# A change to a kernel

A Trainium2 kernel in raw Bass. Each change is traced through the code before it is run; then its result is given, and at the end why.

## The inputs

From the reference program:

~~~python
kernel_name = 'mk_sandwich_d1_jaxref_r8_5b6e8d'
~~~

The reference program's inputs, by name, type and shape:

~~~text
L0_attn_x: float32 [1, 2048, 128]
L0_attn_W_DQ: float32 [128, 32]
L0_attn_W_UQ: float32 [32, 128]
L0_attn_W_QR: float32 [32, 64]
L0_attn_W_DKV: float32 [128, 32]
L0_attn_W_UK: float32 [32, 128]
L0_attn_W_UV: float32 [32, 128]
L0_attn_W_KR: float32 [128, 4]
L0_attn_W_O: float32 [128, 128]
L0_ffn_w1_w: float32 [512, 128]
L0_ffn_w1_s: float32 [512]
L0_ffn_w2_w: float32 [512, 128]
L0_ffn_w2_s: float32 [512]
L0_ffn_h1_w: float32 [512, 512]
L0_ffn_h1_s: float32 [512]
L0_ffn_h2_w: float32 [512, 512]
L0_ffn_h2_s: float32 [512]
L0_ffn_w3_w: float32 [128, 512]
L0_ffn_w3_s: float32 [128]
~~~

## The kernel

This version passes the check below. Parts that the changes do not touch are left out, as marked.

~~~python
from contextlib import ExitStack
import numpy as np
import concourse.bass as bass
from concourse import mybir
F32 = mybir.dt.float32
F32R = mybir.dt.float32r
BF16 = mybir.dt.bfloat16
ALU = mybir.AluOpType
ACT = mybir.ActivationFunctionType
S = 2048
D = 128
H, DH, DR = 16, 8, 4
DQK = DH + DR
LAT = 32
HID = 512
MB = HID // 128
TILE = 512
NT = S // TILE
NB = TILE // 128
KB = S // 128
NQ = H // 4
PARTS = 3
ROWS = PARTS * PARTS * DQK
VW = DH + 1
EPS = 1e-5
SCALE = 1.0 / float(np.sqrt(np.float32(DQK)))
HI = float(np.exp(80.0 * SCALE))
LO = float(np.exp(-80.0 * SCALE))
PBUF = 4
SLOTS = 3
def steps():
    return [(t, kb, max(0, kb - NB * t) * 128) for t in range(NT) for kb in range(NB * (t + 1))]
STEPS = steps()
NSTEP = len(STEPS)
LAST = [NB * (t + 1) * (t + 2) // 2 for t in range(NT)]
EDGE = 7
EVACUATE, TURN, NORMALISE = 1, 3, 3
LAG = 2
SLOT = [h % SLOTS for h in range(2 * NSTEP)]
SLOT_USED = [max(u for u in range(h - 2 * NSTEP, h) if SLOT[u % (2 * NSTEP)] == SLOT[h]) + 1 for h in range(2 * NSTEP)]
LO_STEPS = (28, 30, 32)
LO_PIECES = len(LO_STEPS) * (NQ - 1)
LO_COLS = -(-(3 + 2 * MB) * HID // (LO_PIECES * 128)) * 128
LNB = 4
LN2_ORDER = [("att", 0), ("ffn", 0), ("att", 1), ("att", 2), ("ffn", 1), ("ffn", 2), ("att", 3), ("ffn", 3)]
LN2_NTH = {what: NT + n for n, what in enumerate(LN2_ORDER)}
LN2_SLOT = {what: (NT + n) % LNB for n, what in enumerate(LN2_ORDER)}
FFN_PLAN = [("h1", 1, 0), ("h1", 2, 0), ("h1", 3, 0), ("gate", 0, 1), ("up", 0, 1), ("gate", 1, 1), ("up", 1, 1), ("h2", 0, 0),
            ("gate", 2, 1), ("up", 2, 1), ("h2", 1, 0), ("gate", 3, 1), ("up", 3, 1), ("h2", 2, 0), ("h2", 3, 0),
            ("h1", 0, 1), ("down", 0, 0)]
FF_BANKS = 6
# ... lines 52 to 64 left out
AT, TOTAL = ffn_counts()
def build(nc, x, wdown, wup, table, ident, mask, wo, w12, h12, w3, scales, out):
    with ExitStack() as ctx:
        def sb(name, shape, dt=F32, stack=ctx):
            return stack.enter_context(nc.sbuf_tensor(name, shape, dt))
        def sem(name):
            return ctx.enter_context(nc.semaphore(name))
# ... lines 72 to 83 left out
        stat = sb("stat", [128, LNB, NB, 6])
        mv = sb("mv", [128, LNB, NB, 2])
        var_eps = sb("var_eps", [128, LNB, NB])
        rstd = sb("rstd", [128, LNB, NB])
        neg_half = sb("neg_half", [128, NB])
        lo_max = sb("lo_max", [128, LO_PIECES])
# ... lines 90 to 97 left out
        split.close()
        x1 = sb("x1", [128, KB, D])
        yb = sb("yb", [128, 2, NB, D])
        attnT = sb("attnT", [128, TILE])
        xn2 = sb("xn2", [128, 2, NB, D])
        xTh = sb("xTh", [128, S], F32R)
        xTl = sb("xTl", [128, S], F32R)
# ... lines 105 to 107 left out
        o_y = sb("o_y", [128, NB, D])
        att = ExitStack()
        w_raw = sb("w_raw", [128, 2 * MB * HID], stack=att)
        v_all = sb("v_all", [128, KB, NQ, 4 * VW], stack=att)
        v_quad = sb("v_quad", [128, KB, 4, VW], stack=att)
        k_st = sb("k_st", [ROWS, NT, 4 * TILE], BF16, stack=att)
        q_st = sb("q_st", [ROWS, NT, 4 * TILE], BF16, stack=att)
        msk = sb("msk", [128, 128], stack=att)
        zeros = sb("zeros", [128, NB * 4 * VW], stack=att)
        wd_sb = sb("wd_sb", [128, 3 * 128], stack=att)
        up_raw = sb("up_raw", [128, 512], stack=att)
        up_sb = sb("up_sb", [128, 512], F32R, stack=att)
        proj = ExitStack()
        xn = sb("xn", [128, KB, D], stack=proj)
        xnT = sb("xnT", [128, 2, TILE], stack=proj)
        tab = sb("tab", [128, NT, 2, TILE], stack=proj)
        c_sb = [sb(f"c{i}_sb", [128, TILE], F32R, stack=proj) for i in range(2)]
        proj.close()
        p_sb = sb("p_sb", [128, PBUF, 4, TILE], stack=att)
        att.close()
        ffn = ExitStack()
        g_h = [sb(f"g{i}h", [128, MB, TILE], F32R, stack=ffn) for i in range(3)]
        g_l = [sb(f"g{i}l", [128, MB, TILE], F32R, stack=ffn) for i in range(3)]
        g_f = [sb(f"gf{i}", [128, TILE], stack=ffn) for i in range(4)]
        t_f = [sb(f"tf{i}", [128, TILE], stack=ffn) for i in range(2)]
        r_f = [sb(f"rf{i}", [128, TILE], stack=ffn) for i in range(2)]
        u_f = [sb(f"uf{i}", [128, TILE], stack=ffn) for i in range(2)]
        ffn.close()
        ps = ctx.enter_context(nc.psum_tensor("ps", [128, 8, TILE], F32))
        B_TR, B_C, B_RA, B_RB, B_QC, B_KC, B_V = 0, 1, 3, 4, 5, 6, 7
        B_ACC = 6
        B_MID = [7, 6, 6, 6]
        B_FLAG, B_XT, B_YT = 7, 6, 7
        qk_dram = [nc.dram_tensor(f"qk_parts{t}", [2, NQ, PARTS, DQK, 4, TILE], BF16).ap() for t in range(NT)]
        x_in = [sem(f"x_in{t}") for t in range(NT)]
        tab_in = [sem(f"tab_in{t}") for t in range(NT)]
        id_in = sem("id_in")
        wd_in = sem("wd_in")
        up_in = sem("up_in")
        late_in = sem("late_in")
        ffnw_in = [sem(f"ffnw_in{i}") for i in range(2)]
        up_split = sem("up_split")
        ffnw_split = sem("ffnw_split")
        filled = sem("filled")
        stats_done = sem("stats_done")
        stats_seen = sem("stats_seen")
        mv_done = sem("mv_done")
        var_ready = sem("var_ready")
        rstd_ready = sem("rstd_ready")
        scales_ready = sem("scales_ready")
        xn_ready = sem("xn_ready")
        tr_done = sem("tr_done")
        xnT_ready = sem("xnT_ready")
        down_done = sem("down_done")
# ... lines 162 to 173 left out
        q_in = [sem(f"q_in{t}") for t in range(NT)]
        v_in = sem("v_in")
        scores_done = sem("scores_done")
        exp_done = sem("exp_done")
        clip_done = sem("clip_done")
        pv_done = sem("pv_done")
        acc_zero = sem("acc_zero")
        acc_out = sem("acc_out")
        accT_done = sem("accT_done")
        rcp_done = sem("rcp_done")
        attn_done = sem("attn_done")
        lo_step = sem("lo_step")
        flag_mm = sem("flag_mm")
        flag_ready = sem("flag_ready")
        at_done = sem("at_done")
        attnT_ready = sem("attnT_ready")
        wo_done = sem("wo_done")
        y_copied = sem("y_copied")
        ln_sub = sem("ln_sub")
        ln_mul = sem("ln_mul")
        x1_ready = sem("x1_ready")
        xn2_ready = sem("xn2_ready")
        t2_done = sem("t2_done")
        xTh_ready = sem("xTh_ready")
        xTl_ready = sem("xTl_ready")
        ff_mm = sem("ff_mm")
        ff_act = sem("ff_act")
        ff_dve = sem("ff_dve")
        g_low = sem("g_low")
        u_low = sem("u_low")
        uh_ready = sem("uh_ready")
        yT_done = sem("yT_done")
        o_ready = sem("o_ready")
        oy_copied = sem("oy_copied")
        o_out = sem("o_out")
        block = ctx.enter_context(nc.Block())
        DOWNS, UPS = 4, 5
        OUTS = 3 * PARTS
        FILLS = 6
        def run(extra, key):
            for what, *args in extra.get(key, []):
                what(*args)
        def run_between(extra, t, stage, m):
            if isinstance(t, int):
                run(extra, (t, stage, m))
        def ffn_tiles(eng, segment):
            segment(-1, "first", None)
            segment(0, "mid", "first")
            with eng.Fori(1, NT - 1) as t:
                segment(t, "mid", "mid")
            segment(NT - 1, "last", "mid")
        def products(kind):
            return [(pos, stage, m) for pos, (stage, m, _) in enumerate(FFN_PLAN) if (kind, "mm", pos) in AT]
        def base(name, t):
            return 0 if isinstance(t, int) and t < 0 else t * TOTAL["mid", name] + TOTAL["first", name]
        def done(name, t, kind, prev, pos, before=False):
            if not before:
                return base(name, t) + AT[kind, name, pos] if (kind, name, pos) in AT else None
            if prev is None or (prev, name, pos) not in AT:
                return None
            return base(name, t) - (TOTAL[prev, name] - AT[prev, name, pos])
        def gelu_buffer(pos):
            return [p for p, (stage, _, _) in enumerate(FFN_PLAN) if stage in ("h1", "h2")].index(pos) % len(g_f)
        def earlier(stages, pos, step, n_all):
            order = [p for p, (stage, _, _) in enumerate(FFN_PLAN) if stage in stages]
            i = order.index(pos) - step
            return order[i % n_all], i < 0
        def wait(eng, semaphore, value):
            if not isinstance(value, int) or value > 0:
                eng.wait_ge(semaphore, value)
        def quads(eng, step, tail):
            for s in range(EDGE):
                step(0, s)
            with eng.Fori(0, NQ - 1) as q:
                for s in range(EDGE, NSTEP):
                    step(q, s)
                for s in range(EDGE):
                    step(q + 1, s)
            for s in range(EDGE, NSTEP):
                step(NQ - 1, s)
            tail()
        @block.sync
        def _(sp):
            x_t = x.rearrange("o (t n p) d -> t p (o n) d", t=NT, p=128)
            def load_x(t):
                sp.dma_start(x_sb[:, NB * t:NB * (t + 1), :], x_t[t]).then_inc(x_in[t], 16)
            def load_table(t):
                sp.dma_start(tab[:, t, :, :], table[:, :, t * TILE:(t + 1) * TILE].rearrange("g p n -> p g n")).then_inc(tab_in[t], 16)
# ... lines 262 to 274 left out
            def load_q(quad, t):
                src = qk_dram[t][0, bass.ds(quad, 1)].rearrange("o i d h n -> (o i d) (h n)")
                sp.dma_start(q_st[:, t, :], src.unsqueeze(1).to_broadcast([PARTS * DQK, PARTS, 4 * TILE])).then_inc(q_in[t], 16)
            def load_k(quad, t):
                for i in range(PARTS):
                    src = qk_dram[t][1, bass.ds(quad, 1)].rearrange("o j d h n -> (o d) j (h n)")
                    sp.dma_start(k_st[i * PARTS * DQK:(i + 1) * PARTS * DQK, t, :], src).then_inc(k_in[t], 16)
            def load_first(t):
                sp.wait_ge(parts_out[t], 16 * OUTS)
                load_k(0, t)
                load_q(0, t)
            def store_part(t, n, i):
                sp.wait_ge((part0, part1, part2)[i][n], t + 1)
                if n < 2:
                    dst = qk_dram[t][n, :, i, 0:DH]
                else:
                    dst = qk_dram[t][:, :, i, DH:DQK].rearrange("x q d h n -> (x q) d h n")
                sp.dma_start(dst.rearrange("q d h n -> q (d h) n"), parts[n][t % 2][:, i, :]).then_inc(parts_out[t], 16)
# ... lines 293 to 313 left out
            def store(t):
                sp.dma_start(out_t[:, bass.ds(t * NB, NB), :], x1[:, bass.ds(t * NB, NB), :]).then_inc(o_out, 16)
            with sp.Fori(0, NT - 1) as t:
                sp.wait_ge(o_ready, t + 2)
# ... lines 318 to 322 left out
        def _(pool):
# ... lines 324 to 328 left out
            pool.wait_ge(filled, 5)
            def inverse_root(nth, slot):
                pool.wait_ge(var_ready, nth + 1)
                pool.tensor_tensor(rstd[:, slot, :], var_eps[:, slot, :], neg_half[:], ALU.pow).then_inc(rstd_ready, 1)
            def last_part(n, t):
                pool.wait_ge(part1[n], t + 1)
                pool.tensor_tensor(parts[n][t % 2][:, 2, :], resid[n][t % 2][:], parts[n][t % 2][:, 1, :],
                                   ALU.subtract).then_inc(part2[n], 1)
            inverse_root(0, 0)
            inverse_root(1, 1)
            for t in range(NT):
                if t + 2 < NT:
                    inverse_root(t + 2, t + 2)
                pool.wait_ge(rope_mul, t + 1)
                wait(pool, resid0[2], t)
                pool.tensor_tensor(rope[2][:], rope[0][:], rope[1][:], ALU.add).then_inc(rope_done, 1)
                for n in range(3):
                    last_part(n, t)
            def v_stage(quad, c):
                return pool.tensor_tensor(v_quad[:, NB * c:NB * (c + 1), :, :].rearrange("p k h v -> p k (h v)"),
                                          v_all[:, NB * c:NB * (c + 1), bass.ds(quad, 1), :].rearrange("p k o v -> p k (o v)"),
                                          zeros[:].rearrange("p (k v) -> p k v", k=NB), ALU.add)
# ... lines 351 to 356 left out
            pool.wait_ge(ffnw_in[0], 32)
            def hi(dst, src):
                flat = zeros[:, 0:1]
                for _ in range(len(src.shape) - 2):
                    flat = flat.unsqueeze(1)
                pool.tensor_tensor(dst, src, flat.to_broadcast(src.shape), ALU.add).then_inc(ffnw_split, 1)
            hi(w12h[:], raw12)
            hi(w3h[:], raw3)
            pool.wait_ge(ffnw_split, 2)
            pool.tensor_tensor(w12l, raw12, w12h[:].bitcast(F32), ALU.subtract).then_inc(ffnw_split, 1)
            pool.tensor_tensor(w3l, raw3, w3h[:].bitcast(F32), ALU.subtract).then_inc(ffnw_split, 1)
            pool.wait_ge(ffnw_in[1], 16)
            hi(h12h[:], rawh)
            pool.wait_ge(ffnw_split, 5)
            pool.tensor_tensor(h12l, rawh, h12h[:].bitcast(F32), ALU.subtract).then_inc(ffnw_split, 1)
            with pool.Fori(0, NQ - 1) as q:
                for c in range(NT):
                    pool.wait_ge(pv_done, q * NSTEP + (LAST[NT - 2] + NB * (c + 1)))
                    v_stage(q + 1, c).then_inc(v_in, 1)
            def normalised_add(dst, res, src, y, slot, nth, ready):
                pool.tensor_tensor(y, src, mv[:, slot, :, 0:1].to_broadcast([128, NB, D]), ALU.subtract).then_inc(ln_sub, 1)
                pool.wait_ge(ln_sub, nth + 1)
                pool.tensor_tensor(y, y, rstd[:, slot, :].unsqueeze(2).to_broadcast([128, NB, D]), ALU.mult).then_inc(ln_mul, 1)
                pool.wait_ge(ln_mul, nth + 1)
                pool.tensor_tensor(dst, res, y, ALU.add).then_inc(ready, 1)
            def root(what):
                inverse_root(LN2_NTH[what], LN2_SLOT[what])
            def make_x1(t):
                y, blocks = yb[:, t % 2, :, :], slice(NB * t, NB * (t + 1))
                pool.wait_ge(rstd_ready, LN2_NTH["att", t] + 1)
                normalised_add(x1[:, blocks, :], x_sb[:, blocks, :], y, y, LN2_SLOT["att", t], t, x1_ready)
            root(("att", 0))
            make_x1(0)
            root(("ffn", 0))
            root(("att", 1))
            make_x1(1)
            root(("att", 2))
            root(("ffn", 1))
            make_x1(2)
            pool.sem_inc(o_ready, 1)
            between = {(-1, 3): [(root, ("ffn", 2)), (root, ("att", 3))], (0, 1): [(make_x1, 3)], (0, 3): [(root, ("ffn", 3))]}
            def gpsimd_segment(t, kind, prev):
                if prev == "mid":
                    inverse_root(t + (3 * NT - 1), 0)
                    pool.wait_ge(rstd_ready, t + 3 * NT)
                    pool.wait_ge(oy_copied, t)
                    o = x1[:, bass.ds((t - 1) * NB, NB), :]
                    normalised_add(o, o, o_y[:], o_y[:], 0, t + (NT - 1), o_ready)
                for pos, stage, m in products(kind):
                    if stage == "up":
                        pool.wait_ge(uh_ready, done("u", t, kind, prev, pos))
                        pool.tensor_tensor(g_l[0][:, m, :], u_f[m % 2][:], g_h[0][:, m, :].bitcast(F32), ALU.subtract).then_inc(u_low, 1)
                        if isinstance(t, int):
                            run(between, (t, m))
            ffn_tiles(pool, gpsimd_segment)
            inverse_root(4 * NT - 1, 0)
        @block.scalar
        def _(act):
            def rope_part(n, t):
                if n == 0:
                    act.wait_ge(rope_done, t + 1)
                    act.activation(parts[2][t % 2][:, 0, :], rope[2][:], ACT.Copy).then_inc(part0[2], 1)
                else:
                    second_part(2, t)
            def second_part(n, t):
                act.wait_ge(resid0[n], t + 1)
                act.activation(parts[n][t % 2][:, 1, :], resid[n][t % 2][:], ACT.Copy).then_inc(part1[n], 1)
            def copy_xnT(t):
                act.wait_ge(tr_done, t + 1)
                wait(act, down_done, DOWNS * (t - 1))
                act.activation(xnT[:, t % 2, :], ps[:, B_TR, :], ACT.Copy).then_inc(xnT_ready, 1)
            copy_xnT(0)
            for t in range(NT):
                for i in range(2):
                    act.wait_ge(down_done, DOWNS * t + i + 1)
                    wait(act, up_done, UPS * t)
                    act.activation(c_sb[i][:], ps[:, B_C + i, :], ACT.Copy).then_inc(c_hi, 1)
                    if t > 0:
# ... lines 435 to 452 left out
            def exps(q, s):
                t, kb, c0 = STEPS[s]
                wait(act, pv_done, q * NSTEP + (s - PBUF + 1))
                for half in range(2):
                    h = 2 * s + half
                    act.wait_ge(scores_done, q * (2 * NSTEP) + (h + 1))
                    slot = 2 * SLOT[h]
                    act.activation(p_sb[:, s % PBUF, 2 * half:2 * half + 2, c0:], ps[:, slot:slot + 2, c0:],
                                   ACT.Exp, scale=SCALE).then_inc(exp_done, 1)
            quads(act, exps, lambda: None)
            def evacuate_last():
                act.wait_ge(pv_done, NQ * NSTEP)
                act.wait_ge(accT_done, NQ * NT - 1)
                act.activation(acc_sb[:], ps[:, B_ACC + (NT - 1) % 2, :], ACT.Copy).then_inc(acc_out, 1)
            def ffn_input_hi(t):
                act.wait_ge(t2_done, t + 1)
                act.activation(xTh[:, t * TILE:(t + 1) * TILE], ps[:, B_XT, :], ACT.Copy).then_inc(xTh_ready, 1)
            def copy_attnT(t):
                act.wait_ge(at_done, t + 1)
                act.wait_ge(wo_done, t)
                act.activation(attnT[:], ps[:, B_MID[t], :], ACT.Copy).then_inc(attnT_ready, 1)
            between = {(-1, "gate", 0): [(evacuate_last,)], (-1, "gate", 3): [(ffn_input_hi, 1)], (0, "h1", 1): [(copy_attnT, NT - 1)]}
            act.wait_ge(scales_ready, 1)
# ... lines 476 to 503 left out
        def _(dve):
            def stats(src, nth, slot):
                for n in range(NB):
                    i = dve.bn_stats(stat[:, slot, n, :], src(n))
                i.then_inc(stats_done, 1)
                dve.wait_ge(stats_done, nth + 1)
                if not isinstance(nth, int):
                    dve.sem_inc(stats_seen, 1)
                for n in range(NB):
                    i = dve.bn_aggr(mv[:, slot, n, :], stat[:, slot, n, :])
                i.then_inc(mv_done, 1)
                dve.wait_ge(mv_done, nth + 1)
                dve.tensor_scalar(var_eps[:, slot, :], mv[:, slot, :, 1], EPS, None, ALU.add).then_inc(var_ready, 1)
            def apply_x(dst, src, nth, slot):
                dve.wait_ge(rstd_ready, nth + 1)
                for n in range(NB):
                    i = dve.tensor_scalar(dst(n), src(n), mv[:, slot, n, 0:1], rstd[:, slot, n:n + 1], ALU.subtract, ALU.mult)
                return i
            def stats_x(t):
                dve.wait_ge(x_in[t], 16)
                stats(lambda n: x_sb[:, NB * t + n, :], t, t)
            def norm_x(t):
                apply_x(lambda n: xn[:, NB * t + n, :], lambda n: x_sb[:, NB * t + n, :], t, t).then_inc(xn_ready, 1)
            def split_up_weights():
                dve.wait_ge(up_in, 16)
                dve.tensor_copy(up_sb[:], up_raw[:]).then_inc(up_split, 1)
                dve.wait_ge(up_split, 1)
                for g in (1, 3):
                    r = slice(32 * g, 32 * g + 32)
                    dve.tensor_tensor(up_sb[r, :], up_raw[r, :], up_sb[r, :].bitcast(F32), ALU.subtract).then_inc(up_split, 1)
            def residual(n, t):
                dve.wait_ge(part0[n], t + 1)
                wait(dve, part2[n], t - 1)
                src = ps[:, (B_QC, B_KC)[n], :] if n < 2 else rope[2][:]
                dve.tensor_tensor(resid[n][t % 2][:], src, parts[n][t % 2][:, 0, :], ALU.subtract).then_inc(resid0[n], 1)
            stats_x(0)
            stats_x(1)
# ... lines 541 to 543 left out
            for t in range(NT):
                for i in range(2):
                    dve.wait_ge(c_hi, t * 2 + i + 1)
                    dve.tensor_tensor(c_sb[i][64:128, :], ps[64:128, B_C + i, :], c_sb[i][64:128, :].bitcast(F32),
                                      ALU.subtract).then_inc(c_lo, 1)
                if t > 0:
                    residual(2, t - 1)
# ... lines 551 to 554 left out
                dve.wait_ge(up_done, UPS * t + 3)
                wait(dve, rope_done, t)
                dve.tensor_tensor(rope[0][:], ps[:, B_RA, :], tab[:, t, 0, :], ALU.mult)
                dve.tensor_tensor(rope[1][:], ps[:, B_RB, :], tab[:, t, 1, :], ALU.mult).then_inc(rope_mul, 1)
                residual(0, t)
                residual(1, t)
# ... lines 561 to 566 left out
            dve.wait_ge(late_in, 48)
            dve.tensor_scalar(half_sc[:, 0, :], sc_sb[:, 0:MB], 0.5, None, ALU.mult)
            dve.scalar_tensor_tensor(half_sc[:, 1, :], sc_sb[:, 0:MB], 0.5, sc_sb[:, MB:2 * MB], ALU.mult, ALU.mult).then_inc(scales_ready, 1)
            def clip(q, s, half):
                t, kb, c0 = STEPS[s]
# ... lines 572 to 575 left out
                else:
                    d = p[:, :, c0:c0 + 128]
                    i = dve.scalar_tensor_tensor(d, d, LO, msk[:].unsqueeze(1).to_broadcast([128, 2, 128]), ALU.max, ALU.min)
                    if c0 + 128 < TILE:
                        r = p[:, :, c0 + 128:]
                        i = dve.tensor_scalar(r, r, LO, HI, ALU.max, ALU.min)
                i.then_inc(clip_done, 1)
            def evacuate(q, t):
                dve.wait_ge(pv_done, q * NSTEP + LAST[t])
                wait(dve, accT_done, q * NT + t)
                dve.tensor_copy(acc_sb[:], ps[:, B_ACC + t % 2, :]).then_inc(acc_out, 1)
            def normalise(q, t):
                dve.wait_ge(accT_done, q * NT + (t + 1))
                bank = ps[:, B_ACC + t % 2, :].rearrange("p (n h v) -> p n h v", n=NB, h=4)
                dve.reciprocal(rcp[:], bank[:, :, :, DH]).then_inc(rcp_done, 1)
                dve.wait_ge(rcp_done, q * NT + (t + 1))
                dst = attn[:, NB * t:NB * (t + 1), bass.ds(q * (4 * DH), 4 * DH)].rearrange("p n (h v) -> p n h v", h=4)
                dve.tensor_tensor(dst, bank[:, :, :, 0:DH], rcp[:].unsqueeze(3).to_broadcast([128, NB, 4, DH]), ALU.mult).then_inc(attn_done, 1)
            def largest_lo(q, i):
                dve.wait_ge(ffnw_split, 6)
                n = q * len(LO_STEPS) + i
                dve.tensor_reduce(lo_max[:, bass.ds(n, 1)], w_lo[:, bass.ds(n * LO_COLS, LO_COLS)].bitcast(F32), mybir.AxisListType.X,
                                  ALU.max, apply_absolute_value=True).then_inc(lo_step, 1)
            def all_lo():
                dve.wait_ge(lo_step, LO_PIECES)
                dve.tensor_reduce(lo_any[:], lo_max[:], mybir.AxisListType.X, ALU.max).then_inc(lo_step, 1)
            def any_lo():
                dve.wait_ge(lo_step, LO_PIECES + 1)
                dve.tensor_scalar(lo_any[:], lo_any[:], 0.0, None, ALU.is_gt).then_inc(lo_step, 1)
            def copy_attnT(t):
                dve.wait_ge(at_done, t + 1)
                wait(dve, wo_done, t)
                dve.tensor_copy(attnT[:], ps[:, B_MID[t], :]).then_inc(attnT_ready, 1)
            def take_y(t):
                dve.wait_ge(wo_done, t + 1)
                wait(dve, x1_ready, t - 1)
                dve.tensor_copy(yb[:, t % 2, :, :].rearrange("p n d -> p (n d)"), ps[:, B_MID[t], :]).then_inc(y_copied, 1)
                dve.wait_ge(y_copied, t + 1)
                stats(lambda n: yb[:, t % 2, n, :], LN2_NTH["att", t], LN2_SLOT["att", t])
            def stats_ffn(t):
                dve.wait_ge(x1_ready, t + 1)
                stats(lambda n: x1[:, t * NB + n, :], LN2_NTH["ffn", t], LN2_SLOT["ffn", t])
            def norm_ffn(t):
                wait(dve, t2_done, t - 1)
                apply_x(lambda n: xn2[:, t % 2, n, :], lambda n: x1[:, t * NB + n, :], LN2_NTH["ffn", t], LN2_SLOT["ffn", t]).then_inc(xn2_ready, 1)
            def ffn_input(t):
                cols = slice(t * TILE, (t + 1) * TILE)
                dve.wait_ge(t2_done, t + 1)
                if t != 1:
                    dve.tensor_copy(xTh[:, cols], ps[:, B_XT, :]).then_inc(xTh_ready, 1)
                dve.wait_ge(xTh_ready, t + 1)
                dve.tensor_tensor(xTl[:, cols], ps[:, B_XT, :], xTh[:, cols].bitcast(F32), ALU.subtract).then_inc(xTl_ready, 1)
            def copy_flag():
                dve.wait_ge(flag_mm, 1)
                dve.tensor_copy(lo_flag[:], ps[0:1, B_FLAG, 0:1]).then_inc(flag_ready, 1)
            vector_extra = {
                (1, 7): [(all_lo,)], (2, 0): [(any_lo,)], (2, 4): [(copy_flag,)], (2, 6): [(copy_attnT, 0)], (2, 8): [(take_y, 0)],
                (3, 0): [(stats_ffn, 0)], (3, 2): [(norm_ffn, 0)], (3, 5): [(ffn_input, 0)], (3, 6): [(copy_attnT, 1)],
                (3, 8): [(take_y, 1)], (3, 9): [(copy_attnT, 2)], (3, 11): [(take_y, 2)], (3, 13): [(stats_ffn, 1)],
                (3, 15): [(norm_ffn, 1)]}
            def vector_step(q, s):
                t, kb, c0 = STEPS[s]
                for half in range(2):
                    clip(q, s, half)
                if isinstance(q, int) and q == NQ - 1:
                    run(vector_extra, (t, kb))
                elif s in LO_STEPS:
                    largest_lo(q, LO_STEPS.index(s))
                prev = isinstance(q, int) and q == 0
                if s == EVACUATE and not prev:
                    evacuate(q - 1, NT - 1)
                if s == NORMALISE and not prev:
                    normalise(q - 1, NT - 1)
                if t > 0 and kb == EVACUATE:
                    evacuate(q, t - 1)
                if t > 0 and kb == NORMALISE:
                    normalise(q, t - 1)
            quads(dve, vector_step, lambda: None)
            between = {
                (-1, "up", 3): [(normalise, NQ - 1, NT - 1), (ffn_input, 1)],
                (0, "h1", 1): [(stats_ffn, 2)], (0, "h1", 2): [(norm_ffn, 2)], (0, "h1", 3): [(take_y, 3)],
                (0, "up", 1): [(ffn_input, 2)], (0, "up", 3): [(stats_ffn, 3)], (0, "h2", 2): [(norm_ffn, 3)], (0, "down", 0): [(ffn_input, 3)]}
            def output_stats(t):
                dve.wait_ge(yT_done, t + 1)
                dve.wait_ge(o_ready, t + 1)
                if not isinstance(t, int) or t < NT - 1:
                    dve.tensor_copy(o_y[:].rearrange("p n d -> p (n d)"), ps[:, B_YT, :]).then_inc(oy_copied, 1)
                stats(lambda n: ps[:, B_YT, n * D:(n + 1) * D], t + 3 * NT, 0)
            def vector_segment(t, kind, prev):
                for pos, stage, m in products(kind):
                    bank = ps[:, pos % FF_BANKS, :]
                    if stage == "gate":
                        dve.wait_ge(ff_act, done("act", t, kind, prev, pos))
                        dve.scalar_tensor_tensor(r_f[m % 2][:], t_f[m % 2][:], 1.0, bank, ALU.add, ALU.mult).then_inc(ff_dve, 1)
                    elif stage == "up":
                        dve.wait_ge(ff_mm, done("mm", t, kind, prev, pos))
                        dve.wait_ge(ff_dve, done("dve", t, kind, prev, pos - 1))
                        other, before = earlier(("up",), pos, 2, MB)
                        used = done("u", t, kind, prev, other, before)
                        if used is not None:
                            dve.wait_ge(u_low, used)
                        dve.scalar_tensor_tensor(u_f[m % 2][:], bank, half_sc[:, 1, m:m + 1], r_f[m % 2][:], ALU.mult, ALU.mult).then_inc(ff_dve, 1)
                        dve.wait_ge(ff_dve, done("dve", t, kind, prev, pos))
                        dve.tensor_copy(g_h[0][:, m, :], u_f[m % 2][:]).then_inc(uh_ready, 1)
                    elif stage in ("h1", "h2"):
                        gen = {"h1": 1, "h2": 2}[stage]
                        dve.wait_ge(ff_act, done("act", t, kind, prev, pos))
                        dve.tensor_tensor(g_l[gen][:, m, :], g_f[gelu_buffer(pos)][:], g_h[gen][:, m, :].bitcast(F32),
                                          ALU.subtract).then_inc(g_low, 1)
                    run_between(between, t, stage, m)
                    if pos == 0 and prev == "mid":
                        output_stats(t - 1)
            ffn_tiles(dve, vector_segment)
            output_stats(NT - 1)
            last = slice(NB * (NT - 1), NB * NT)
            apply_x(lambda n: o_y[:, n, :], lambda n: ps[:, B_YT, n * D:(n + 1) * D], 4 * NT - 1, 0).then_inc(ln_mul, 1)
            dve.wait_ge(ln_mul, 2 * NT)
            dve.tensor_tensor(x1[:, last, :], x1[:, last, :], o_y[:], ALU.add).then_inc(o_ready, 1)
        @block.tensor
        def _(pe):
            def transpose4(bank, src):
                for n in range(NB):
                    i = pe.transpose(ps[:, bank, n * 128:(n + 1) * 128], src(n), id_sb[:])
                return i
            def turn_x(t):
                pe.wait_ge(xn_ready, t + 1)
                wait(pe, xnT_ready, t)
                transpose4(B_TR, lambda n: xn[:, NB * t + n, :]).then_inc(tr_done, 1)
            pe.wait_ge(id_in, 16)
            turn_x(0)
            pe.wait_ge(wd_in, 16)
            for t in range(NT):
                pe.wait_ge(xnT_ready, t + 1)
                wait(pe, c_lo, t * 2)
                for i in range(2):
                    pe.matmul(ps[:, B_C + i, :], wd_sb[:, i * 128:(i + 1) * 128], xnT[:, t % 2, :], start=True, stop=True).then_inc(down_done, 1)
                wait(pe, rope_mul, t)
                for i in range(2):
                    pe.matmul(ps[64:128, B_RA + i, :], wd_sb[:, 256 + i * 64:256 + (i + 1) * 64], xnT[:, t % 2, :],
# ... lines 715 to 718 left out
                pe.wait_ge(c_lo, t * 2 + 1)
                wait(pe, resid0[0], t)
                pe.matmul(ps[:, B_QC, :], up_sb[:, 0:128], c_sb[0][:], start=True, stop=True).then_inc(up_done, 1)
                for i in range(2):
                    pe.matmul(ps[0:64, B_RA + i, :], up_sb[:, 128 + i * 64:128 + (i + 1) * 64], c_sb[0][:],
                              start=True, stop=True).then_inc(up_done, 1)
                pe.wait_ge(c_lo, t * 2 + 2)
                wait(pe, resid0[1], t)
                pe.matmul(ps[:, B_KC, :], up_sb[:, 256:384], c_sb[1][:], start=True, stop=True).then_inc(up_done, 1)
                wait(pe, v_copied, t)
                for n in range(NB):
                    i = pe.matmul(ps[:, B_V, n * 128:(n + 1) * 128], c_sb[1][:, n * 128:(n + 1) * 128], up_sb[:, 384:512], start=True, stop=True)
                i.then_inc(up_done, 1)
            def scores(q, h):
                s, half = h // 2, h % 2
                t, kb, c0 = STEPS[s]
                if kb == 0 and half == 0:
                    pe.wait_ge(q_in[t], (q + 1) * 16)
                if kb == NB * t and half == 0:
                    pe.wait_ge(k_in[t], (q + 1) * (16 * PARTS))
                wait(pe, exp_done, q * (2 * NSTEP) + SLOT_USED[h])
                for j in range(2):
                    head = (2 * half + j) * TILE
                    key = head + (kb % NB) * 128
                    i = pe.matmul(ps[:, 2 * SLOT[h] + j, c0:], k_st[:, kb // NB, key:key + 128],
                                  q_st[:, t, head + c0:head + TILE], start=True, stop=True)
                i.then_inc(scores_done, 1)
            def weigh(q, s):
                t, kb, c0 = STEPS[s]
                if isinstance(q, int) and q == 0 and s == 0:
                    pe.wait_ge(acc_zero, 1)
                pe.wait_ge(clip_done, q * (2 * NSTEP) + (2 * s + 2))
                if kb == NB * t:
                    pe.wait_ge(v_in, q * NT + (t + 1))
                if kb == 0:
                    wait(pe, attn_done, q * NT + (t - 1))
                for j in range(4):
                    i = pe.matmul(ps[32 * j:32 * j + VW, B_ACC + t % 2, c0:], v_quad[:, kb, j, :], p_sb[:, s % PBUF, j, c0:],
                                  start=(kb == 0), stop=(kb == NB * (t + 1) - 1))
                i.then_inc(pv_done, 1)
            def turn(q, t):
                pe.wait_ge(acc_out, q * NT + (t + 1))
                transpose4(B_ACC + t % 2, lambda n: acc_sb[:, n * 128:(n + 1) * 128]).then_inc(accT_done, 1)
            def turn_attn(t):
                pe.wait_ge(attn_done, (NQ - 1) * NT + t + 1)
                if B_MID[t] == B_FLAG:
                    pe.wait_ge(flag_ready, 1)
                transpose4(B_MID[t], lambda n: attn[:, t * NB + n, :]).then_inc(at_done, 1)
            def project(t):
                pe.wait_ge(late_in, 48)
                pe.wait_ge(attnT_ready, t + 1)
                for n in range(NB):
                    i = pe.matmul(ps[:, B_MID[t], n * D:(n + 1) * D], attnT[:, n * 128:(n + 1) * 128], wo_sb[:], start=True, stop=True)
                i.then_inc(wo_done, 1)
            def turn_x1(t, bank_free):
                pe.wait_ge(*bank_free)
                pe.wait_ge(xn2_ready, t + 1)
                transpose4(B_XT, lambda n: xn2[:, t % 2, n, :]).then_inc(t2_done, 1)
            def flag_sum():
                pe.wait_ge(lo_step, LO_PIECES + 2)
                pe.wait_ge(attn_done, (NQ - 1) * NT + 2)
                pe.matmul(ps[0:1, B_FLAG, 0:1], lo_any[:], ones_col[:], start=True, stop=True).then_inc(flag_mm, 1)
            def then(semaphore, value, what, *args):
                pe.wait_ge(semaphore, value)
                what(*args)
            tensor_extra = {
                (2, 5): [(flag_sum,)], (2, 7): [(turn_attn, 0)], (2, 9): [(project, 0)],
                (3, 6): [(turn_x1, 0, (attn_done, (NQ - 1) * NT + 3))], (3, 7): [(then, xTl_ready, 1, turn_attn, 1)], (3, 9): [(project, 1)],
                (3, 10): [(then, y_copied, 2, turn_attn, 2)], (3, 12): [(project, 2)]}
            def tensor_step(q, s):
                first = isinstance(q, int) and q == 0
                scores(q, 2 * s)
                scores(q, 2 * s + 1)
                if s >= LAG:
                    weigh(q, s - LAG)
                elif not first:
                    weigh(q - 1, NSTEP + s - LAG)
                t, kb, _ = STEPS[s]
                if s == TURN and not first:
                    turn(q - 1, NT - 1)
                if t > 0 and kb == TURN:
                    turn(q, t - 1)
                if isinstance(q, int) and q == NQ - 1:
                    run(tensor_extra, (t, kb))
            def tensor_tail():
                for s in range(NSTEP - LAG, NSTEP):
                    weigh(NQ - 1, s)
            pe.wait_ge(xnT_ready, NT)
            pe.wait_ge(c_lo, 2 * NT)
            pe.wait_ge(rope_mul, NT)
            pe.wait_ge(resid0[0], NT)
            quads(pe, tensor_step, tensor_tail)
            def product(bank, terms, with_lo):
                n, last = 0, (4 if with_lo else 2) * len(terms) - 1
                for ready, wh, wl, ah, al in terms:
                    if ready is not None:
                        pe.wait_ge(*ready)
                    for w, v in ((wh, ah), (wh, al), (wl, ah), (wl, al))[:4 if with_lo else 2]:
                        i = pe.matmul(ps[:, bank, :], w, v, start=(n == 0), stop=(n == last))
                        n += 1
                i.then_inc(ff_mm, 1)
            between = {
                (-1, "up", 3): [(turn, NQ - 1, NT - 1), (turn_x1, 1, (y_copied, 3))],
                (0, "h1", 1): [(then, xTl_ready, 2, turn_attn, 3)], (0, "h1", 2): [(project, 3)],
                (0, "up", 1): [(turn_x1, 2, (y_copied, 4))], (0, "down", 0): [(turn_x1, 3, (xTl_ready, 3))]}
            def turn_output(t):
                last = isinstance(t, int) and t == NT - 1
                pe.wait_ge(ff_act, base("act", t) + TOTAL["last" if last else "mid", "act"])
                pe.wait_ge(mv_done, t + 3 * NT)
                transpose4(B_YT, lambda n: y_sb[:, n * 128:(n + 1) * 128]).then_inc(yT_done, 1)
            def tensor_segment(with_lo):
                def segment(t, kind, prev):
                    for pos, stage, m in products(kind):
                        bank = pos % FF_BANKS
                        here = [p for p, _, _ in products(kind) if p < pos and p % FF_BANKS == bank]
                        there = [p for p, _, _ in products(prev) if p % FF_BANKS == bank]
                        if here or there:
# ... lines 836 to 838 left out
                        else:
                            used = [h for h in range(2 * NSTEP) if SLOT[h] == bank // 2][-1]
                            pe.wait_ge(exp_done, (NQ - 1) * (2 * NSTEP) + (used + 1))
                        cols = slice(m * 128, (m + 1) * 128)
                        low = base("low", t)
                        if stage in ("gate", "up"):
                            g = ("gate", "up").index(stage)
                            tok = bass.ds((t + 1) * TILE, TILE)
                            pe.wait_ge(xTl_ready, t + 2)
                            terms = [(None, w12h[:, g, cols], w12l[:, g, cols], xTh[:, tok], xTl[:, tok])]
                        elif stage == "h1":
                            terms = [((u_low, base("u", t) + (k + 1)) if m == 0 else None, h12h[:, 0, k, cols], h12l[:, 0, k, cols],
                                      g_h[0][:, k, :], g_l[0][:, k, :]) for k in range(MB)]
# ... lines 852 to 858 left out
                        product(bank, terms, with_lo)
                        run_between(between, t, stage, m)
                        if pos == 0 and prev == "mid":
                            turn_output(t - 1)
                return segment
            pe.wait_ge(flag_ready, 1)
            flag = pe.value_load(lo_flag[0:1, 0:1].bitcast(mybir.dt.int32))
            with pe.If(flag != 0):
# ... lines 867 to 871 left out
def kernel(L0_attn_x, L0_attn_W_DQ, L0_attn_W_UQ, L0_attn_W_QR, L0_attn_W_DKV, L0_attn_W_UK, L0_attn_W_UV,
# ... lines 873 to 886 left out
    arrays = {
        "x": a(L0_attn_x),
        "wdown": np.concatenate([np.tile(a(L0_attn_W_DQ), (1, 4)), np.tile(a(L0_attn_W_DKV), (1, 4)), kr[:, dim], kr[:, dim ^ 1]], axis=1),
        "wup": np.tile(wup, (4, 1)),
        "table": np.stack([np.tile(cos[dim], (2, 1)), np.tile(sin[dim], (2, 1))]).astype(np.float32),
# ... lines 892 to 897 left out
"scales": np.concatenate([a(v).reshape(-1, 128) for v in (L0_ffn_w1_s, L0_ffn_w2_s, L0_ffn_h1_s, L0_ffn_h2_s, L0_ffn_w3_s)]).T,
# ... lines 899 to 901 left out
    for name, v in arrays.items():
        v = np.ascontiguousarray(v)
        ins["in_" + name] = v
        args[name] = nc.dram_tensor("in_" + name, v.shape, F32, kind="ExternalInput").ap()
    args["out"] = nc.dram_tensor("out", (1, S, D), F32, kind="ExternalOutput").ap()
# ... lines 907 to 910 left out
~~~

## The check

Each version is built for the chip and then run in the instruction-level simulator with its race detector on. The run must end, and the outputs must be finite and agree with the reference within bounds. A version can fail by a data race, a semaphore race, a deadlock, NaN or inf, wrong values, a read of memory that it has not written, or a refusal by the build. The simulator fills memory that was never written with NaN and refuses most reads of bytes that still belong to an earlier tile.

## Change 1, to the kernel above

~~~diff
--- before.py
+++ after.py
@@ -137,7 +137,7 @@
         B_TR, B_C, B_RA, B_RB, B_QC, B_KC, B_V = 0, 1, 3, 4, 5, 6, 7
         B_ACC = 6
         B_MID = [7, 6, 6, 6]
-        B_FLAG, B_XT, B_YT = 7, 6, 7
+        B_FLAG, B_XT, B_YT = 6, 6, 7
         qk_dram = [nc.dram_tensor(f"qk_parts{t}", [2, NQ, PARTS, DQK, 4, TILE], BF16).ap() for t in range(NT)]
         x_in = [sem(f"x_in{t}") for t in range(NT)]
         tab_in = [sem(f"tab_in{t}") for t in range(NT)]
@@ -192,6 +192,7 @@
         ln_sub = sem("ln_sub")
         ln_mul = sem("ln_mul")
         x1_ready = sem("x1_ready")
+        xn2_sub = sem("xn2_sub")
         xn2_ready = sem("xn2_ready")
         t2_done = sem("t2_done")
         xTh_ready = sem("xTh_ready")
@@ -385,16 +386,25 @@
                 y, blocks = yb[:, t % 2, :, :], slice(NB * t, NB * (t + 1))
                 pool.wait_ge(rstd_ready, LN2_NTH["att", t] + 1)
                 normalised_add(x1[:, blocks, :], x_sb[:, blocks, :], y, y, LN2_SLOT["att", t], t, x1_ready)
+            def make_xn2(t):
+                what = ("ffn", t)
+                root(what)
+                slot, y, src = LN2_SLOT[what], xn2[:, t % 2, :, :], x1[:, NB * t:NB * (t + 1), :]
+                pool.wait_ge(rstd_ready, LN2_NTH[what] + 1)
+                wait(pool, t2_done, t - 1)
+                pool.tensor_tensor(y, src, mv[:, slot, :, 0:1].to_broadcast([128, NB, D]), ALU.subtract).then_inc(xn2_sub, 1)
+                pool.wait_ge(xn2_sub, t + 1)
+                pool.tensor_tensor(y, y, rstd[:, slot, :].unsqueeze(2).to_broadcast([128, NB, D]), ALU.mult).then_inc(xn2_ready, 1)
             root(("att", 0))
             make_x1(0)
-            root(("ffn", 0))
+            make_xn2(0)
             root(("att", 1))
             make_x1(1)
             root(("att", 2))
-            root(("ffn", 1))
+            make_xn2(1)
             make_x1(2)
             pool.sem_inc(o_ready, 1)
-            between = {(-1, 3): [(root, ("ffn", 2)), (root, ("att", 3))], (0, 1): [(make_x1, 3)], (0, 3): [(root, ("ffn", 3))]}
+            between = {(-1, 3): [(make_xn2, 2), (root, ("att", 3))], (0, 1): [(make_x1, 3)], (0, 3): [(root, ("ffn", 3))]}
             def gpsimd_segment(t, kind, prev):
                 if prev == "mid":
                     inverse_root(t + (3 * NT - 1), 0)
@@ -610,6 +620,7 @@
                 dve.wait_ge(wo_done, t + 1)
                 wait(dve, x1_ready, t - 1)
                 dve.tensor_copy(yb[:, t % 2, :, :].rearrange("p n d -> p (n d)"), ps[:, B_MID[t], :]).then_inc(y_copied, 1)
+            def stats_att(t):
                 dve.wait_ge(y_copied, t + 1)
                 stats(lambda n: yb[:, t % 2, n, :], LN2_NTH["att", t], LN2_SLOT["att", t])
             def stats_ffn(t):
@@ -629,10 +640,10 @@
                 dve.wait_ge(flag_mm, 1)
                 dve.tensor_copy(lo_flag[:], ps[0:1, B_FLAG, 0:1]).then_inc(flag_ready, 1)
             vector_extra = {
-                (1, 7): [(all_lo,)], (2, 0): [(any_lo,)], (2, 4): [(copy_flag,)], (2, 6): [(copy_attnT, 0)], (2, 8): [(take_y, 0)],
-                (3, 0): [(stats_ffn, 0)], (3, 2): [(norm_ffn, 0)], (3, 5): [(ffn_input, 0)], (3, 6): [(copy_attnT, 1)],
-                (3, 8): [(take_y, 1)], (3, 9): [(copy_attnT, 2)], (3, 11): [(take_y, 2)], (3, 13): [(stats_ffn, 1)],
-                (3, 15): [(norm_ffn, 1)]}
+                (1, 3): [(all_lo,)], (1, 4): [(any_lo,)], (1, 6): [(copy_flag,)], (2, 4): [(copy_attnT, 0)], (2, 6): [(take_y, 0)],
+                (3, 0): [(stats_att, 0)], (3, 4): [(copy_attnT, 1)], (3, 5): [(stats_ffn, 0)],
+                (3, 6): [(take_y, 1)], (3, 7): [(stats_att, 1)], (3, 9): [(ffn_input, 0)], (3, 10): [(copy_attnT, 2)],
+                (3, 12): [(take_y, 2)], (3, 13): [(stats_att, 2)], (3, 14): [(stats_ffn, 1)]}
             def vector_step(q, s):
                 t, kb, c0 = STEPS[s]
                 for half in range(2):
@@ -653,7 +664,7 @@
             quads(dve, vector_step, lambda: None)
             between = {
                 (-1, "up", 3): [(normalise, NQ - 1, NT - 1), (ffn_input, 1)],
-                (0, "h1", 1): [(stats_ffn, 2)], (0, "h1", 2): [(norm_ffn, 2)], (0, "h1", 3): [(take_y, 3)],
+                (0, "h1", 1): [(stats_ffn, 2)], (0, "h1", 3): [(take_y, 3), (stats_att, 3)],
                 (0, "up", 1): [(ffn_input, 2)], (0, "up", 3): [(stats_ffn, 3)], (0, "h2", 2): [(norm_ffn, 3)], (0, "down", 0): [(ffn_input, 3)]}
             def output_stats(t):
                 dve.wait_ge(yT_done, t + 1)
@@ -752,6 +763,8 @@
                     pe.wait_ge(v_in, q * NT + (t + 1))
                 if kb == 0:
                     wait(pe, attn_done, q * NT + (t - 1))
+                    if isinstance(q, int) and q == NQ - 1:
+                        pe.wait_ge(*{2: (flag_ready, 1), 3: (y_copied, 1)}[t])
                 for j in range(4):
                     i = pe.matmul(ps[32 * j:32 * j + VW, B_ACC + t % 2, c0:], v_quad[:, kb, j, :], p_sb[:, s % PBUF, j, c0:],
                                   start=(kb == 0), stop=(kb == NB * (t + 1) - 1))
@@ -761,8 +774,6 @@
                 transpose4(B_ACC + t % 2, lambda n: acc_sb[:, n * 128:(n + 1) * 128]).then_inc(accT_done, 1)
             def turn_attn(t):
                 pe.wait_ge(attn_done, (NQ - 1) * NT + t + 1)
-                if B_MID[t] == B_FLAG:
-                    pe.wait_ge(flag_ready, 1)
                 transpose4(B_MID[t], lambda n: attn[:, t * NB + n, :]).then_inc(at_done, 1)
             def project(t):
                 pe.wait_ge(late_in, 48)
@@ -776,15 +787,14 @@
                 transpose4(B_XT, lambda n: xn2[:, t % 2, n, :]).then_inc(t2_done, 1)
             def flag_sum():
                 pe.wait_ge(lo_step, LO_PIECES + 2)
-                pe.wait_ge(attn_done, (NQ - 1) * NT + 2)
+                pe.wait_ge(attn_done, (NQ - 1) * NT + 1)
                 pe.matmul(ps[0:1, B_FLAG, 0:1], lo_any[:], ones_col[:], start=True, stop=True).then_inc(flag_mm, 1)
             def then(semaphore, value, what, *args):
                 pe.wait_ge(semaphore, value)
                 what(*args)
             tensor_extra = {
-                (2, 5): [(flag_sum,)], (2, 7): [(turn_attn, 0)], (2, 9): [(project, 0)],
-                (3, 6): [(turn_x1, 0, (attn_done, (NQ - 1) * NT + 3))], (3, 7): [(then, xTl_ready, 1, turn_attn, 1)], (3, 9): [(project, 1)],
-                (3, 10): [(then, y_copied, 2, turn_attn, 2)], (3, 12): [(project, 2)]}
+                (1, 6): [(flag_sum,)], (2, 4): [(turn_attn, 0)], (2, 6): [(project, 0)], (3, 4): [(turn_attn, 1)], (3, 6): [(project, 1)],
+                (3, 9): [(turn_x1, 0, (y_copied, 2))], (3, 10): [(then, xTl_ready, 1, turn_attn, 2)], (3, 12): [(project, 2)]}
             def tensor_step(q, s):
                 first = isinstance(q, int) and q == 0
                 scores(q, 2 * s)
~~~

### Trace

1. Hunks in order.
   - `B_FLAG` moves from bank 7 to bank 6.
   - New semaphore `xn2_sub`.
   - GpSimd gains `make_xn2(t)` for t = 0, 1, 2 (root, subtract, multiply into `xn2`), replacing bare roots.
   - `take_y` loses its statistics, which become `stats_att`.
   - `vector_extra` is rescheduled and `norm_ffn` 0 and 1 are dropped. In `between`, `norm_ffn` 2 is dropped and `stats_att` 3 added.
   - `weigh` gains a wait at kb == 0 of the last quad: `flag_ready` for t=2, `y_copied` for t=3.
   - `turn_attn` loses its `flag_ready` wait.
   - `flag_sum` waits `attn_done` 13 instead of 14.
   - `tensor_extra` is rescheduled.

2. Step numbers. NSTEP = 4+8+12+16 = 40. (1,kb) is s=4+kb, (2,kb) is s=12+kb, (3,kb) is s=24+kb. Integer q = 3 occurs only for s ≥ EDGE = 7. The earliest extra, (1,3), is s=7, so it is reached. In `weigh`, integer q = 3 begins at s=5, so kb == 0 there gives only s=12 and s=24. The dict keyed 2 and 3 is never asked for 0 or 1.

3. Flag chain. `largest_lo` runs at s=28, 30, 32 for q=0..2, giving `lo_step` 9. `all_lo` at s=7 makes 10, and `any_lo` at s=8 makes 11. `flag_sum` at PE s=10 waits for 11 and for `attn_done` 13. That 13th increment is `normalise(3, 0)` at VectorE s=7, the last reader of bank 6 for t=0. Weighing of t=1 uses bank 7. Bank 6 is next written by weigh(12) at PE s=14, behind `flag_ready` 1, raised by `copy_flag` at VectorE s=10. Does its `start=True` disturb an open group? None is open in bank 6. The flag move closes.

4. LayerNorm numbering. New VectorE order: att0 (s=24, nth 4), ffn0 (s=29, nth 5), att1 (s=31, nth 6), att2 (s=37, nth 7), ffn1 (s=38, nth 8), then ffn2 9, att3 10, ffn3 11. This equals LN2_ORDER, so `var_ready` counts match GpSimd's roots.

5. `make_xn2` operands are all SBUF, legal for GpSimd. `x1` is ordered because `stats_ffn` waits `x1_ready` before raising `var_ready`. The subtract is followed by a wait on `xn2_sub` t+1 before the multiply rereads `y`. Reuse of `xn2[0]` at t=2 waits `t2_done` 1. `mv` slot 1 is rewritten by ffn2 only after `x1_ready` 3, raised after `make_xn2(0)` had waited for its subtract. `xn2_ready` reaches 3 from GpSimd and 4 from VectorE. VectorE's fourth follows `ffn_input(2)`, which waits `t2_done` 3, itself behind `xn2_ready` 3, so the increments are ordered.

6. Can the new positions deadlock? A PE extra at s' needs clips only up to s'-1, and VectorE at s needs scores(s). Pairs: `turn_attn(0)`/`copy_attnT(0)` both s=16; `project(0)`/`take_y(0)` both s=18; `turn_attn(1)`/`copy_attnT(1)` both s=28; `project(1)`/`take_y(1)` both s=30; `turn_x1(0)`/`ffn_input(0)` both s=33; `turn_attn(2)`/`copy_attnT(2)` both s=34. `weigh(24)` at PE s=26 waits `y_copied` 1 from VectorE s=18. GpSimd at ffn0 waits for VectorE s=29, which needs `x1_ready` 1 from the earlier `make_x1(0)`. No cycle appears.

7. `yb` with statistics delayed: `take_y(2)` rewrites half 0 at s=36 after `x1_ready` 1, and `make_x1(0)` by then followed `stats_att(0)`. Clean.

8. Bank 7 around `turn_attn(0)`. In quad 3, t=1 accumulates into bank 7 for s=4..11 (PE s=6..13). VectorE evacuates it at s=13. PE runs `turn(3, 1)` into bank 7 at s=15. VectorE at s=15, after clip(15), runs `normalise(3, 1)`: `dve.reciprocal(rcp[:], bank[:, :, :, DH])`, then a multiply reading `bank[:, :, :, 0:DH]`, both from bank 7. That multiply raises `attn_done` to 14.

9. Next, PE s=16 runs `turn_attn(0)`: `pe.wait_ge(attn_done, (NQ - 1) * NT + t + 1)` is 13, already met at s=7. It then does `transpose4(B_MID[t], ...)` with `B_MID[0]` = 7. Does any other PE wait order it behind `normalise(3, 1)`? `scores(3, 32)` needs the exp of h=29, step 14. `scores(3, 33)` needs h=30, step 15, from ScalarE only. `weigh(3, 14)` waits `clip_done` through step 14, issued on VectorE before clip(15) and the normalise. `flag_ready` comes from VectorE s=10. The next wait for 14 is in weigh(24), at PE s=26. Nothing closes it.

10. Before the change, `turn_attn(0)` waited `flag_ready`. That flag's matmul had waited `attn_done` 14, so the removed line and the lowered count together carried the missing edge. PE now writes bank 7 on all partitions while VectorE may still read it. The Trainium skill's PSUM page says the hardware does not arbitrate a TensorE write against a VectorE access in one bank and quadrant; it is a collision that corrupts readers.

11. Bank 6 shows the same pattern later. `turn(3, 2)` at PE s=27 and `normalise(3, 2)` at VectorE s=27 use bank 6 and raise 15. `turn_attn(1)` at PE s=28 waits only 14 and writes `B_MID[1]` = 6. The old order put `turn_x1(0, (attn_done, 15))` first. Now weigh(26) supplies only clips through step 26, and `y_copied` 1 is from s=18. This one is open too.

12. Weighing: `turn_attn(2)` at s=34 has `xTl_ready` 1 ahead of it, raised after VectorE s=27, and is covered. The LayerNorm move and the flag move hold. The earliest fault is the unordered bank 7 access between `turn_attn(0)` and `normalise(3, 1)`, with bank 6 behind it. No semaphore path exists on any schedule, so a race detector should report it before any wrong value is compared. The forecast is a data race.

Verdict before the run: it fails with a data race (chance of passing: 4 in 100).

### Result

The version failed with a data race.

~~~text
PsumBankConflict: PSUM bank conflict (core 0): DVE READ(ps) and the earlier PE WRITE(ps) both use PSUM bank 7, partitions 0-31, and nothing orders them: the earlier instruction is PE instruction #1213 and engine DVE is only synchronized with PE instructions through #1201.
Prior Instruction I-3665 :  PE Matmult out=[dt.float32@ps_set+3968:[[4096, 128], [1, 128]]] in=[dt.float32@id_sb_set:[[128, 128], [1, 128]], dt.float32@attn_set+384:[[2048, 128], [1, 128]]] start_tensor_calc=True stop_tensor_calc=True is_transpose=True tile_size=(128, 128) tile_position=(0, 0)  update:S[at_done]++1
Current Instruction I-2156 : DVE Reciprocal wait:S[accT_done]>=14 out=[dt.float32@rcp_set:[[16, 128], [1, 16]]] in=[dt.float32@ps_set+3592:[[4096, 128], [32, 16]]]  update:S[rcp_done]++1
~~~

## Trying a fix

Steps 8 to 10: the `at_done` transpose is `turn_attn(0)`, and the `Reciprocal` waiting `accT_done` 14 is `normalise(3, 1)`, both in bank 7. Step 11's bank 6 twin needs the same cure. The two transposes must wait for `attn_done` 14 and 15.

~~~diff
--- before.py
+++ after.py
@@ -794,5 +794,6 @@
                 what(*args)
             tensor_extra = {
-                (1, 6): [(flag_sum,)], (2, 4): [(turn_attn, 0)], (2, 6): [(project, 0)], (3, 4): [(turn_attn, 1)], (3, 6): [(project, 1)],
+                (1, 6): [(flag_sum,)], (2, 4): [(then, attn_done, (NQ - 1) * NT + 2, turn_attn, 0)], (2, 6): [(project, 0)],
+                (3, 4): [(then, attn_done, (NQ - 1) * NT + 3, turn_attn, 1)], (3, 6): [(project, 1)],
                 (3, 9): [(turn_x1, 0, (y_copied, 2))], (3, 10): [(then, xTl_ready, 1, turn_attn, 2)], (3, 12): [(project, 2)]}
             def tensor_step(q, s):
~~~

`attn_done` 14 and 15 come from the multiplies that end `normalise(3, 1)` and `normalise(3, 2)`, so both banks are released. VectorE raises them at s=15 and s=27, after PE's `turn` in those steps, and PE waits at s=16 and s=28, so no cycle arises. `turn_attn(2)` keeps its count, since 16 comes too late for it. The remaining risk is a fault hidden in the moved LayerNorm or left-out lines. Chance of passing: 88 in 100.

The patched version passed the check.

The pass confirms that the patched version raises no race, deadlock or wrong value in the simulator; it was not run on a chip. The patch cures the fault: both added waits are orderings that the bank reuse needs. It gives up only the unsafe overlap and keeps the new schedule. No run tested the bank 6 wait alone, so its need rests on the code. The inner waits of `turn_attn` for 13 and 14 stay, now redundant.

## Why change 1 failed

The deciding rule is in the Trainium skill's PSUM page: a TensorE write and a VectorE read of one bank and quadrant must be ordered, since the chip does not arbitrate and colliding readers get wrong data. On a chip the reads could return wrong data when the two overlap, and also when they come after the transpose, which overwrites the columns that they read; not run.

Before the change, `flag_sum` at (2, 5) waited for 14 ahead of `turn_attn(0)` on PE.

The trace in hindsight. Steps 8 and 9 decided it, and the message confirms their pair and bank.

Step 10 is false in "the removed line and the lowered count together carried the missing edge". The wait for 14 in the earlier `flag_sum`, ahead of `turn_attn(0)` on PE, was enough by itself. The earlier `flag_ready` wait was a second cover, since `copy_flag` then ran at VectorE step 16, after `normalise(3, 1)`. In the changed kernel a kept `flag_ready` wait would not supply the edge, because `copy_flag` now runs at VectorE step 10, before `normalise(3, 1)` at step 15.

The second fault, in step 11, holds by the code, though no message names it. The patched version waits for 15 there.

Its pass supports, in the simulator, the closures of the flag, LayerNorm and deadlock doubts in steps 3 to 7.

To carry over. When a change moves a PE instruction, or moves, removes or lowers a wait on PE, list every PE write that relied on that wait. For each reused PSUM bank, check that some remaining ordering covers the last VectorE or ScalarE access to it.
